# Final residual add and result write-out moved from the Vector engine to the Tensor and Scalar engines, with index-spread order and norm evacuation adjusted

A Trainium2 kernel in raw Bass, reviewed for correctness before it was run.

## The reference

~~~python
import numpy as np
import jax
import jax.numpy as jnp
def _softmax(x, axis=-1):
    return jax.nn.softmax(x, axis=axis)
def _gelu(x):
    return jax.nn.gelu(x, approximate=True)
def _silu(x):
    return jax.nn.silu(x)
def _sigmoid(x):
    return jax.nn.sigmoid(x)
def _layernorm(x, axis=-1, eps=1e-05):
    m = jnp.mean(x, axis=axis, keepdims=True)
    v = jnp.var(x, axis=axis, keepdims=True)
    return (x - m) / jnp.sqrt(v + eps)
def _scatter_add(tgt, idx, src, axis=0):
    return tgt.at[idx].add(src)
def _segment_sum(src, seg, n):
    return jax.ops.segment_sum(src, seg, n)
kernel_name = 'mk_gps_d1_gnn_r8_d6d706'
def setup_inputs(seed: int=0):
    np.random.seed(seed)
    _w = jnp.asarray
    def _rec_inputs():
        import jax
        import jax.numpy as jnp
        _gk = jax.random.key(seed)
        x = -0.0002117 + 1 * jax.random.normal(jax.random.fold_in(_gk, 1), (1250, 512), jnp.float32)
        _s = jax.random.randint(jax.random.fold_in(_gk, 2), (10000,), 0, 1250, jnp.int32)
        _d = jax.random.randint(jax.random.fold_in(_gk, 3), (10000,), 0, 1250, jnp.int32)
        _loop = jnp.arange(1250, dtype=jnp.int32)
        src = jnp.concatenate([_s, _d, _loop])
        dst = jnp.concatenate([_d, _s, _loop])
        _o = jnp.argsort(dst, stable=True)
        src = src[_o]
        dst = dst[_o]
        return (x, src, dst)
    x, src, dst = _rec_inputs()
    def _L0_gnn_setup():
        import jax, jax.numpy as jnp
        import numpy as np
        N_NODES = 6250
        N_EDGES = 187500
        D = 512
        LN_EPS = 1e-05
        def _layer_norm(x, gamma, beta):
            mu = jnp.mean(x, axis=-1, keepdims=True)
            var = jnp.mean(jnp.square(x - mu), axis=-1, keepdims=True)
            return (x - mu) * jax.lax.rsqrt(var + LN_EPS) * gamma + beta
        key = jax.random.key(seed)
        ks = jax.random.split(key, 8)
        scale = 1.0 / np.sqrt(D)
        return {'node_feature': jax.random.normal(ks[0], (N_NODES, D), dtype=jnp.float32), 'edge_index': jax.random.randint(ks[1], (2, N_EDGES), 0, N_NODES, dtype=jnp.int32), 'W_l': jax.random.uniform(ks[2], (D, D), jnp.float32, -scale, scale), 'b_l': jnp.zeros((D,), jnp.float32), 'W_r': jax.random.uniform(ks[3], (D, D), jnp.float32, -scale, scale), 'gamma': jnp.ones((D,), jnp.float32), 'beta': jnp.zeros((D,), jnp.float32)}
    _L0_gnn_all = _L0_gnn_setup()
    _L0_gnn_in = {k: v for k, v in _L0_gnn_all.items() if k in ('W_l', 'b_l', 'W_r', 'gamma', 'beta')}
    del _L0_gnn_all
    def _L0_mix_setup():
        import jax, jax.numpy as jnp
        import numpy as np
        NUM_HEADS = 16
        EPS = 1e-15
        key = jax.random.key(seed)
        k1, k2, k3, k4 = jax.random.split(key, 4)
        B, N, C = (4, 2048, 512)
        x = jax.random.normal(k1, (B, N, C), dtype=jnp.float32)
        qkv_weight = jax.random.normal(k2, (3 * C, C), dtype=jnp.float32) * 0.02
        proj_weight = jax.random.normal(k3, (C, C), dtype=jnp.float32) * 0.02
        proj_bias = jax.random.normal(k4, (C,), dtype=jnp.float32) * 0.02
        return {'x': x, 'qkv_weight': qkv_weight, 'proj_weight': proj_weight, 'proj_bias': proj_bias}
    _L0_mix_all = _L0_mix_setup()
    _L0_mix_in = {k: v for k, v in _L0_mix_all.items() if k in ('qkv_weight', 'proj_weight', 'proj_bias')}
    del _L0_mix_all
    def _L0_ffn_setup():
        import jax, jax.numpy as jnp
        import numpy as np
        B, S, D, O = (1, 256, 512, 512)
        H, QD, K, PK = (8, 256, 16, 256)
        N = PK * PK
        HALF = QD // 2
        def _l2norm(x):
            n = jnp.sqrt(jnp.sum(x * x, axis=-1, keepdims=True))
            return x / jnp.maximum(n, 1e-12)
        key = jax.random.key(seed)
        ks = jax.random.split(key, 9)
        return {'hidden_states': jax.random.normal(ks[0], (B, S, D), jnp.float32), 'Wq': jax.random.normal(ks[1], (H * QD, D), jnp.float32) * 0.02, 'bq': jnp.zeros((H * QD,), jnp.float32), 'ln_g': jnp.ones((QD,), jnp.float32), 'ln_b': jnp.zeros((QD,), jnp.float32), 'keys0': jax.random.normal(ks[2], (PK, HALF), jnp.float32) * 0.02, 'keys1': jax.random.normal(ks[3], (PK, HALF), jnp.float32) * 0.02, 'expert_down': jax.random.normal(ks[4], (N, D), jnp.float32) * 0.02, 'expert_up': jax.random.normal(ks[5], (N, O), jnp.float32) * 0.02}
    _L0_ffn_all = _L0_ffn_setup()
    _L0_ffn_in = {k: v for k, v in _L0_ffn_all.items() if k in ('Wq', 'bq', 'ln_g', 'ln_b', 'keys0', 'keys1', 'expert_down', 'expert_up')}
    del _L0_ffn_all
    return {'x': x, 'src': src, 'dst': dst, 'L0_gnn_W_l': _L0_gnn_in['W_l'], 'L0_gnn_b_l': _L0_gnn_in['b_l'], 'L0_gnn_W_r': _L0_gnn_in['W_r'], 'L0_gnn_gamma': _L0_gnn_in['gamma'], 'L0_gnn_beta': _L0_gnn_in['beta'], 'L0_mix_qkv_weight': _L0_mix_in['qkv_weight'], 'L0_mix_proj_weight': _L0_mix_in['proj_weight'], 'L0_mix_proj_bias': _L0_mix_in['proj_bias'], 'L0_ffn_Wq': _L0_ffn_in['Wq'], 'L0_ffn_bq': _L0_ffn_in['bq'], 'L0_ffn_ln_g': _L0_ffn_in['ln_g'], 'L0_ffn_ln_b': _L0_ffn_in['ln_b'], 'L0_ffn_keys0': _L0_ffn_in['keys0'], 'L0_ffn_keys1': _L0_ffn_in['keys1'], 'L0_ffn_expert_down': _L0_ffn_in['expert_down'], 'L0_ffn_expert_up': _L0_ffn_in['expert_up']}
def reference(x, src, dst, L0_gnn_W_l, L0_gnn_b_l, L0_gnn_W_r, L0_gnn_gamma, L0_gnn_beta, L0_mix_qkv_weight, L0_mix_proj_weight, L0_mix_proj_bias, L0_ffn_Wq, L0_ffn_bq, L0_ffn_ln_g, L0_ffn_ln_b, L0_ffn_keys0, L0_ffn_keys1, L0_ffn_expert_down, L0_ffn_expert_up):
    import jax
    import jax.numpy as jnp
    def _L0_gnn_ref(node_feature, edge_index, W_l, b_l, W_r, gamma, beta):
        import jax, jax.numpy as jnp
        import numpy as np
        N_NODES = 6250
        N_EDGES = 187500
        D = 512
        LN_EPS = 1e-05
        def _layer_norm(x, gamma, beta):
            mu = jnp.mean(x, axis=-1, keepdims=True)
            var = jnp.mean(jnp.square(x - mu), axis=-1, keepdims=True)
            return (x - mu) * jax.lax.rsqrt(var + LN_EPS) * gamma + beta
        n = node_feature.shape[0]
        residual = node_feature
        h = _layer_norm(node_feature, gamma, beta)
        src, dst = (edge_index[0], edge_index[1])
        summed = jax.ops.segment_sum(h[src], dst, num_segments=n)
        cnt = jax.ops.segment_sum(jnp.ones((src.shape[0],), h.dtype), dst, num_segments=n)
        mean = summed / jnp.maximum(cnt, 1.0)[:, None]
        out = mean @ W_l.T + b_l + h @ W_r.T
        out = jax.nn.relu(out)
        return out + residual
    def _L0_mix_ref(x, qkv_weight, proj_weight, proj_bias):
        import jax, jax.numpy as jnp
        import numpy as np
        NUM_HEADS = 16
        EPS = 1e-15
        B, N, C = x.shape
        H = NUM_HEADS
        D = C // H
        qkv = (x @ qkv_weight.T).reshape(B, N, 3, C)
        q = jax.nn.relu(qkv[:, :, 0]).reshape(B, N, H, D)
        k = jax.nn.relu(qkv[:, :, 1]).reshape(B, N, H, D)
        v = qkv[:, :, 2].reshape(B, N, H, D)
        qf = q.astype(jnp.float32)
        kf = k.astype(jnp.float32)
        vf = v.astype(jnp.float32)
        v_pad = jnp.concatenate([vf, jnp.ones_like(vf[..., :1])], axis=-1)
        vk = jnp.einsum('bnhc,bnhd->bhcd', v_pad, kf)
        vk_q = jnp.einsum('bnhd,bhcd->bnhc', qf, vk)
        proj_input = (vk_q[..., :-1] / (vk_q[..., -1:] + EPS)).astype(x.dtype).reshape(B, N, C)
        return proj_input @ proj_weight.T + proj_bias
    def _L0_ffn_ref(hidden_states, Wq, bq, ln_g, ln_b, keys0, keys1, expert_down, expert_up):
        import jax, jax.numpy as jnp
        import numpy as np
        B, S, D, O = (1, 256, 512, 512)
        H, QD, K, PK = (8, 256, 16, 256)
        N = PK * PK
        HALF = QD // 2
        def _l2norm(x):
            n = jnp.sqrt(jnp.sum(x * x, axis=-1, keepdims=True))
            return x / jnp.maximum(n, 1e-12)
        b, s, d = hidden_states.shape
        q = (hidden_states @ Wq.T + bq).reshape(b, s, H, QD)
        mu = jnp.mean(q, axis=-1, keepdims=True)
        var = jnp.mean((q - mu) ** 2, axis=-1, keepdims=True)
        q = (q - mu) / jnp.sqrt(var + 1e-05) * ln_g + ln_b
        q0, q1 = (q[..., :HALF], q[..., HALF:])
        s0 = jnp.einsum('bshq,eq->bshe', _l2norm(q0), _l2norm(keys0))
        s1 = jnp.einsum('bshq,eq->bshe', _l2norm(q1), _l2norm(keys1))
        sc0, ix0 = jax.lax.top_k(s0, K)
        sc1, ix1 = jax.lax.top_k(s1, K)
        cs = (sc0[..., :, None] + sc1[..., None, :]).reshape(b, s, H, K * K)
        ci = (ix0[..., :, None] + ix1[..., None, :]).reshape(b, s, H, K * K)
        fs, pos = jax.lax.top_k(cs, K)
        fi = jnp.take_along_axis(ci, pos, axis=-1)
        w = jax.nn.softmax(fs, axis=-1)
        down = expert_down[fi]
        up = expert_up[fi]
        inner = jnp.einsum('bsd,bshkd->bshk', hidden_states, down)
        act = jax.nn.gelu(inner, approximate=False)
        out = jnp.einsum('bshk,bshko->bso', act * w, up)
        return out
    edge_index = jnp.stack([src, dst])
    xn = _layernorm(x, axis=-1)
    x = x + _L0_gnn_ref(xn, edge_index, L0_gnn_W_l, L0_gnn_b_l, L0_gnn_W_r, L0_gnn_gamma, L0_gnn_beta) + _L0_mix_ref(xn[None], L0_mix_qkv_weight, L0_mix_proj_weight, L0_mix_proj_bias)[0]
    x = x + _L0_ffn_ref(_layernorm(x, axis=-1)[None], L0_ffn_Wq, L0_ffn_bq, L0_ffn_ln_g, L0_ffn_ln_b, L0_ffn_keys0, L0_ffn_keys1, L0_ffn_expert_down, L0_ffn_expert_up)[0]
    return x
_drawn_inputs = setup_inputs
def setup_inputs(seed=0):
    import zlib
    import numpy as np
    out = dict(_drawn_inputs(seed))
    spreads = {'L0_gnn_b_l': (0.0, 0.1),
     'L0_gnn_gamma': (1.0, 0.2),
     'L0_gnn_beta': (0.0, 0.278),
     'L0_ffn_bq': (0.0, 0.8),
     'L0_ffn_ln_g': (1.0, 0.6),
     'L0_ffn_ln_b': (0.0, 0.8)}
    factors = {'L0_mix_qkv_weight': 8.0,
     'L0_mix_proj_weight': 8.0,
     'L0_mix_proj_bias': 6.161,
     'L0_ffn_Wq': 8.0,
     'L0_ffn_keys0': 8.0,
     'L0_ffn_keys1': 8.0,
     'L0_ffn_expert_down': 8.0,
     'L0_ffn_expert_up': 8.0}
    for name, (base, spread) in spreads.items():
        noise = np.random.default_rng([zlib.crc32(name.encode()), seed]).standard_normal(out[name].shape)
        drawn = base * np.exp(spread * noise) if base else spread * noise
        out[name] = jnp.asarray(drawn.astype(out[name].dtype))
    for name, factor in factors.items():
        out[name] = (out[name] * factor).astype(out[name].dtype)
    return out
~~~

## The kernel before

This version passed the check below.

Parts that the change does not touch are left out, as marked.

~~~python
from contextlib import ExitStack
import concourse.bass as bass
from concourse import mybir
def build(nc, x, src, dst, W_l, b_l, W_r, gamma, beta, qkv_w, proj_w, proj_b,
          Wq, bq, ln_g, ln_b, keys0, keys1, e_down, e_up, out):
    dt = mybir.dt
    F32, F16, BF16, I32, U32 = dt.float32, dt.float16, dt.bfloat16, dt.int32, dt.uint32
    ALU = mybir.AluOpType
    ACT = mybir.ActivationFunctionType
    AX = mybir.AxisListType
    ds = bass.ds
    N, D = x.shape
    T = 125
    NT = N // T
    KC = D // 128
    E = src.shape[0]
    NC = E // T
    CH = NC // 2
    AB = 418
    AW = 3 * AB
    EPS = 1e-5
    EPS_DEN = 1e-15
    H, QD = 8, 256
    TK = 16
    NK = keys0.shape[0]
    ROWS = [TK // (i + 1) for i in range(TK)]
    OFF = [sum(ROWS[:i]) for i in range(TK)]
    C = sum(ROWS)
    PAIRS = ((0, 1), (1, 2), (2, 3), (3, 4), (4, 5), (5, 8), (8, 16))
    GC = 4
    GROUPS_MAX = -(-NC // GC)
    RING = 2
    LO, HI = 64, 8
    TP = 126
    WSCALE = 1024.0
    LOWEST = -3.0e38
    LEAST_NORM = 1e-12
    ctx = ExitStack()
    with ctx:
        def sb(name, shape, dtype=F32):
            return ctx.enter_context(nc.sbuf_tensor(name, shape, dtype))
        def sem(name):
            return ctx.enter_context(nc.semaphore(name))
        ps = ctx.enter_context(nc.psum_tensor("ps", [128, 8, 512], F32))
# ... lines 45 to 52 left out
        P = arena[0:T, 0:5120].rearrange("p (t d) -> p t d", d=D)
        R = arena[0:T, 5120:10240].rearrange("p (t d) -> p t d", d=D)
# ... lines 55 to 107 left out
        AT = side[0:T, 2 * AW:2 * AW + NT * T].rearrange("p (s t) -> p s t", s=NT)
# ... lines 109 to 143 left out
        GT = hT1[:, :, :]
# ... lines 145 to 184 left out
        GROUPS = [(rows(qkv_w, g), qkvT[:, :, 512 * g:512 * (g + 1)]) for g in range(3)]
        GROUPS += [(rows(W_l, 0), WlT), (rows(W_r, 0), WrT), (rows(proj_w, 0), projT)]
        EARLY = len(GROUPS)
        GROUPS += [(rows(Wq, g), WqT[:, :, 512 * g:512 * (g + 1)]) for g in range(4)]
        GROUPS += [(rows(e_down, 0), downT)]
        PREP_BANK = [0, 1, 3, 4]
        BUFFERS = [stage[:, 0, :, :], stage[:, 1, :, :], arena[:, 10240:12288].rearrange("p (o d) -> p o d", o=4),
                   arena[:, 12288:14336].rearrange("p (o d) -> p o d", o=4),
                   side[:, 0:2048].rearrange("p (o d) -> p o d", o=4)]
        BUFFER_OF = [0, 1, 2, 3, 0, 1, 0, 1, 4, 0, 1]
        def loads(g):
            return BUFFER_OF[:g + 1].count(BUFFER_OF[g])
        FROM_ONE = [
# ... lines 198 to 217 left out
        def _(sp):
# ... lines 219 to 229 left out
            load(1)
            sp.dma_start(xs[:, 0, :], x[0:T, :]).then_inc(x0_loaded, 16)
            for g in range(2, EARLY):
                load(g)
            sp.dma_start(xs[:, 1:NT, :], x[T:N, :].rearrange("(t p) d -> p t d", p=T)).then_inc(x_loaded, 16)
            for g in range(EARLY, EARLY + 3):
                load(g)
# ... lines 237 to 239 left out
            for g in range(EARLY + 3, len(GROUPS)):
                load(g)
            sp.dma_start(up[:, :, :], e_up[0:512, :].rearrange("(j p) d -> p j d", p=128)).then_inc(up_loaded, 16)
            with sp.Fori(0, NT) as i:
                sp.wait_ge(res_ready, i + 2)
                sp.dma_start(out[ds(i * T, T), :], res[:, :]).then_inc(stored, 16)
            sp.wait_ge(stored, 16 * NT + 1)
        @block.gpsimd
        def _(pool):
# ... lines 249 to 294 left out
            def stats(n, j):
                a = slice(2 * j, 2 * j + 2)
                pool.wait_ge(ssq_ready, n * 8 + (2 * j + 2))
                pool.sem_inc(sums_open, 1)
                nc.gpsimd.tensor_scalar(rs[:, a], ssq[:, a], EPS, None, ALU.add).then_inc(qvar_ready, 1)
                pool.wait_ge(qvar_ready, n * 4 + (j + 1))
                rsqrt(rs[:, a], qstat_ready)
# ... lines 302 to 305 left out
            def inverse_norms(n):
                pool.wait_ge(nvar_ready, n + 1)
                rsqrt(nrm[:, :], nrstd_ready)
            def index_sums(i):
# ... lines 310 to 318 left out
            def prologue():
# ... lines 320 to 327 left out
                inverse_norms(0)
            def iteration(i, p, n, n2):
                if n is not None:
                    stats(n, 0)
# ... lines 332 to 343 left out
        def _(act):
# ... lines 345 to 364 left out
            def transposed(i, u):
                act.wait_ge(hT_ps, i + 2)
                for k in range(KC):
                    nc.scalar.activation(hT[u][:, k, :], ps[:, 1, T * k:T * k + T], ACT.Identity,
                                         scale=gcol[:, k:k + 1], bias=bcol[:, k:k + 1])\
                        .then_inc(hT_ready, 1)
            def iteration1(i, u, more=True):
                act.wait_ge(mm_ready, i * 5 + 1)
                nc.scalar.activation(P[:, ds(i, 1), :], ps[0:T, 2:3, :], ACT.Copy).then_inc(p_out, 1)
                act.wait_ge(mm_ready, i * 5 + 3)
                act.wait_ge(kv_done, i + 1)
# ... lines 376 to 390 left out
            def mean_and_projection(p):
# ... lines 392 to 395 left out
                act.wait_ge(proj_ready, p + 2)
                nc.scalar.activation(projS, ps[0:T, 5, :], ACT.Copy).then_inc(proj_out, 1)
            def counts_out(m, b):
                act.wait_ge(AT_ps, m * 3 + (b + 2))
# ... lines 400 to 403 left out
            def iteration2(m, p, q):
# ... lines 405 to 414 left out
                act.wait_ge(pin_ready, m + 1)
                nc.scalar.activation(den, ps[:, 6, 0:4 * T].rearrange("p (g t) -> p g t", g=4), ACT.Copy,
                                     bias=EPS_DEN).then_inc(den_out, 1)
                counts_out(m, 2)
            tiles(act, iteration2, lambda: mean_and_projection(NT - 1))
            def queries_in(n):
                act.wait_ge(yT_ps, n + 1)
                nc.scalar.activation(yT, ps[:, 2, 0:4 * T].rearrange("p (k t) -> p k t", k=KC), ACT.Copy)\
                    .then_inc(yT_ready, 1)
            def square(n, j):
# ... lines 425 to 434 left out
            def affine(n, j):
# ... lines 436 to 442 left out
                last.then_inc(vT_ready, 1)
            def scores_out(n, j, cur):
                for h in (2 * j, 2 * j + 1):
                    if cur is not None:
                        act.wait_ge(topk_done, cur * 8 + (h + 1))
                    act.wait_ge(s_ps, n * 8 + (h + 2))
                    nc.scalar.activation(sc[:, h, :, :],
                                         ps[0:T, 3 + h % 2, :].rearrange("p (f e) -> p f e", f=2), ACT.Copy)\
                        .then_inc(sc_ready, 1)
            def activate(n, p):
                if p is not None:
                    act.wait_ge(G_ready, n)
                act.wait_ge(inner_ps, n + 1)
                act.sem_inc(gelu_open, 1)
                nc.scalar.activation(gelu2[:, ds(n % 2, 1), :], ps[:, 7:8, 0:4 * T], ACT.Gelu)\
                    .then_inc(gelu_ready, 1)
            def spread_sums(i, q):
                if q == 0:
                    act.wait_ge(ci_ready, i + 1)
                a = slice(2 * q, 2 * q + 2)
                nc.scalar.activation(cirep[:, a, :, :], ci[:, a, :].unsqueeze(3).to_broadcast([T, 2, C, TK]), ACT.Copy)\
                    .then_inc(cirep_ready, 1)
            def expert_weights_out(p):
                for b in range(2):
                    act.wait_ge(W_ps, p * 2 + (b + 1))
                    c = min(64, T - 64 * b)
                    nc.scalar.activation(W0[:, 64 * b:64 * b + c, :],
                                         ps[:, 5 + b, 0:8 * c].rearrange("p (t j) -> p t j", j=8)[:, :, 0:4],
                                         ACT.Copy, scale=1.0 / WSCALE).then_inc(W0_ready, 1)
            def scores(n, cur, p):
                affine(n, 0)
                scores_out(n, 0, cur)
                square(n, 2)
                affine(n, 1)
                normalize(n, 2)
                if cur is not None:
                    spread_sums(cur, 0)
                    spread_sums(cur, 1)
                scores_out(n, 1, cur)
                square(n, 3)
                affine(n, 2)
                normalize(n, 3)
                activate(n, p)
                scores_out(n, 2, cur)
                affine(n, 3)
                if cur is not None:
                    spread_sums(cur, 2)
                    spread_sums(cur, 3)
                scores_out(n, 3, cur)
            def prologue():
                queries_in(0)
                square(0, 0)
                square(0, 1)
                normalize(0, 0)
                normalize(0, 1)
                scores(0, None, None)
                queries_in(1)
                square(1, 0)
                square(1, 1)
            def iteration(i, p, n, n2):
                if n is not None:
                    normalize(n, 0)
                    normalize(n, 1)
                if p is not None:
                    expert_weights_out(p)
                if n is not None:
                    scores(n, i, p)
                else:
                    for q in range(4):
                        spread_sums(i, q)
                if n2 is not None:
                    queries_in(n2)
                if p is None:
                    act.wait_ge(iotas_ready, 1)
                act.wait_ge(exp_in, i + 1)
                nc.scalar.activation(fs[:, :, :], fs[:, :, :], ACT.Exp).then_inc(exp_out, 1)
                if n2 is not None:
                    square(n2, 0)
                act.wait_ge(wT_ps, i + 1)
                nc.scalar.activation(wh16[:, 0:T], ps[:, 7, 0:T], ACT.Copy, scale=WSCALE).then_inc(wh_ready, 1)
                if n2 is not None:
                    square(n2, 1)
            iterations(act, prologue, iteration)
            expert_weights_out(NT - 1)
        @block.vector
        def _(dve):
            def prep(g):
                for o in (0, 2):
                    dve.wait_ge(prep_tr, 4 * g + o + 1)
                    nc.vector.tensor_copy(GROUPS[g][1][:, :, 128 * o:128 * o + 128],
                                          ps[:, PREP_BANK[o], :].rearrange("p (k q) -> p k q", k=KC))\
                        .then_inc(prep_dve, 1)
            steps = [0]
            def step(ins):
                steps[0] += 1
                ins.then_inc(dve_step, 1)
                dve.wait_ge(dve_step, steps[0])
            def clear_steps(n):
                dve.wait_ge(dve_step, n)
                dve.sem_clear(dve_step)
            dve.wait_ge(edges_loaded, 32)
            step(nc.vector.tensor_copy(edge_f[:, :, :, :], edge_i[:, :, :, :]))
            nc.vector.tensor_reduce(ends[:, 0:2], edge_f[:, 1, :, :], AX.X, ALU.min)
            step(nc.vector.tensor_reduce(ends[:, 2:4], edge_f[:, 1, :, :], AX.X, ALU.max))
            nc.vector.tensor_copy(ends_b, ends[:, :].unsqueeze(2).to_broadcast([CH, 4, NT])).then_inc(edge_cast, 1)
            prep(0)
            dve.wait_ge(edge_tr, 1)
            nc.vector.tensor_copy(ecol[:, 0:2 * NC], ps[0:T, 7, 0:2 * NC])\
                .then_inc(ecol_ready, 1)
# ... lines 552 to 559 left out
            def both_norms(i):
                nc.vector.bn_stats(bn[:, 0, :], xs[:, ds(i, 1), :].rearrange("p a d -> p (a d)"))\
                    .then_inc(dve_step, 1)
                dve.wait_ge(dve_step, 1)
                nc.vector.bn_aggr(mv[:, 0, :], bn[:, 0, :]).then_inc(dve_step, 1)
                dve.wait_ge(dve_step, 2)
                nc.vector.tensor_scalar(rs[:, 0:1], mv[:, 0, 1:2], EPS, None, ALU.add)\
                    .then_inc(var1_ready, 1)
                dve.wait_ge(rstd1_ready, i * 2 + 1)
                dve.wait_ge(xnT_ps, i + 1)
                dve.wait_ge(xs_ready, i + 1)
                nc.vector.tensor_scalar(xn, xs[:, ds(i, 1), :].rearrange("p a d -> p (a d)"), mv[:, 0, 0:1],
                                        rs[:, 0:1], ALU.subtract, ALU.mult).then_inc(xn_ready, 1)
                dve.wait_ge(xn_ready, i + 1)
# ... lines 574 to 576 left out
                dve.wait_ge(dve_step, 4)
                nc.vector.tensor_scalar(rs[:, 1:2], mv[:, 1, 1:2], EPS, None, ALU.add)\
                    .then_inc(var1_ready, 1)
                dve.wait_ge(rstd1_ready, i * 2 + 2)
# ... lines 581 to 584 left out
            def transposed(i, u):
                dve.wait_ge(xnT_ps, i + 2)
                nc.vector.tensor_copy(xnT[:, u, :, :], ps[:, 0, 0:4 * T].rearrange("p (k t) -> p k t", k=KC))\
                    .then_inc(xnT_ready, 1)
            def iteration1(i, u, more=True):
                if more:
                    both_norms(i + 1)
# ... lines 592 to 604 left out
            step(nc.vector.tensor_reduce(kss[:, :], keysN[:, :, :], AX.X, ALU.add))
            nc.vector.tensor_scalar(kss[:, :], kss[:, :], LEAST_NORM ** 2, None, ALU.max).then_inc(kss_ready, 1)
            dve.wait_ge(bq_loaded, 16)
            step(nc.vector.memset(bq3[:, :], 0.0))
# ... lines 609 to 682 left out
            def attend(p):
                dve.wait_ge(A_out, p + 2)
                dve.wait_ge(mean_out, p + 1)
                nc.vector.tensor_scalar(cnt[:, 1:2], cnt[:, 0:1], 1.0, None, ALU.max).then_inc(dve_step, 1)
                dve.wait_ge(dve_step, 1)
                nc.vector.reciprocal(cnt[:, 1:2], cnt[:, 1:2]).then_inc(degree_ready, 1)
# ... lines 689 to 693 left out
            def sum_up(q, k=2):
# ... lines 695 to 698 left out
                nc.vector.scalar_tensor_tensor(out=gnn[:, :].unsqueeze(1), in0=gnn[:, :].unsqueeze(1), scalar=0.0,
                                               in1=xs[:, ds(q, 1), :], op0=ALU.max, op1=ALU.add).then_inc(dve_step, 1)
                dve.wait_ge(dve_step, k + 2)
                dve.wait_ge(proj_out, q + 2)
# ... lines 703 to 705 left out
                dve.sem_inc(scores_seen, 1)
                nc.vector.bn_stats(bn[:, 0, :], xs[:, ds(q, 1), :].rearrange("p a d -> p (a d)")).then_inc(dve_step, 1)
                dve.wait_ge(dve_step, k + 3)
                nc.vector.bn_aggr(mv[:, 0, :], bn[:, 0, :]).then_inc(dve_step, 1)
# ... lines 710 to 712 left out
            def iteration2(m, p, q):
# ... lines 714 to 718 left out
                if p is not None and q is None:
                    dve.wait_ge(prep_act, 2 * len(GROUPS))
                    dve.wait_ge(prep_dve, 2 * len(GROUPS))
                    nc.vector.tensor_reduce(wmean[:, :, :], WqT.rearrange("p k (h e) -> p k h e", h=H), AX.X, ALU.add)\
                        .then_inc(dve_step, 1)
                    dve.wait_ge(dve_step, 3)
# ... lines 725 to 729 left out
            def center_weights(ks):
                w = WqT.rearrange("p k (h e) -> p k h e", h=H)
                for k in ks:
                    last = nc.vector.tensor_tensor(w[:, k, :, :], w[:, k, :, :],
                                                   wmean[:, k, :].unsqueeze(2).to_broadcast([128, H, QD]), ALU.subtract)
                last.then_inc(Wq_centered, 1)
            def norm_x1(n, first=False):
                if not first:
                    dve.wait_ge(yT_ps, n)
                nc.vector.tensor_scalar(y, xs[:, ds(n, 1), :].rearrange("p a d -> p (a d)"), x1mean[:, ds(n, 1)],
                                        x1rstd[:, ds(n, 1)], ALU.subtract, ALU.mult).then_inc(y_ready, 1)
            def last_tiles():
# ... lines 742 to 747 left out
                dve.wait_ge(yrstd_ready, 1)
                norm_x1(0, True)
                sum_up(NT - 1, 0)
                clear_steps(4)
            tiles(dve, iteration2, last_tiles)
            count = [0]
            def done(ins):
                count[0] += 1
                ins.then_inc(dve_step, 1)
                return count[0]
            def need(k):
                dve.wait_ge(dve_step, k)
            def two_rounds(pairs):
                k = [done(nc.vector.max(v[:, 0:8], x)) for x, x2, v, p in pairs]
                k2 = []
                for (x, x2, v, p), kk in zip(pairs, k):
                    need(kk)
                    k2.append(done(nc.vector.match_replace(x2, v[:, 0:8], x, LOWEST)))
                    nc.vector.max_index(p[:, 0:8], v[:, 0:8], x)
                k = []
                for (x, x2, v, p), kk in zip(pairs, k2):
                    need(kk)
                    k.append(done(nc.vector.max(v[:, 8:16], x2)))
                for (x, x2, v, p), kk in zip(pairs, k):
                    need(kk)
                    last = nc.vector.max_index(p[:, 8:16], v[:, 8:16], x2)
                return last
            def sort_scores(i, h):
                dve.wait_ge(sc_ready, i * H + (h + 2))
                dve.sem_inc(scores_seen, 1)
                two_rounds([(sc[:, h, f, :], sc2[:, f, :], top[:, f, h, :], topi[:, f, h, :]) for f in range(2)])\
                    .then_inc(topk_done, 1)
            def norms_out(n):
                dve.wait_ge(nrm_ps, n * 4 + 5)
                need(done(nc.vector.tensor_copy(nrm[:, :], norms)))
                nc.vector.tensor_scalar(nrm[:, :], nrm[:, :], LEAST_NORM ** 2, None, ALU.max).then_inc(nvar_ready, 1)
            def pair_and_weigh(i, p, n, n2):
                dve.wait_ge(topk_done, i * H + H)
                nc.vector.tensor_copy(topif, topi).then_inc(topif_ready, 1)
                if n2 is not None:
                    norm_x1(n2)
                if p is not None:
                    finish(p)
                dve.wait_ge(nrstd_ready, i + 1)
                k = done(nc.vector.tensor_tensor(top, top, nrm[:, :].rearrange("p (f h) -> p f h", f=2).unsqueeze(3)
                                                 .to_broadcast([T, 2, H, TK]), ALU.mult))
                need(k)
                a, b = top[:, 0, :, :], top[:, 1, :, :]
                for i0, i1 in PAIRS:
                    w, m = ROWS[i0], i1 - i0
                    o = cs[:, :, OFF[i0]:OFF[i0] + m * w].rearrange("p h (i j) -> p h i j", j=w)
                    k = done(nc.vector.tensor_tensor(
                        o, a[:, :, i0:i1].unsqueeze(3).to_broadcast([T, H, m, w]),
                        b[:, :, 0:w].unsqueeze(2).to_broadcast([T, H, m, w]), ALU.add))
                need(k)
                for h2 in range(0, H, 2):
                    k = done(two_rounds([(cs[:, h, :], cs2[:, h % 2, :], fs[:, h, :], posi[:, h, :])
                                         for h in (h2, h2 + 1)]))
                need(k)
                k_pos = done(nc.vector.tensor_copy(posf, posi))
                k = done(nc.vector.tensor_copy(esum[:, :], fs[:, :, 0]))
                need(k)
                nc.vector.tensor_tensor(fs, fs, esum[:, :].unsqueeze(2).to_broadcast([T, H, TK]),
                                        ALU.subtract).then_inc(exp_in, 1)
                k = done(nc.vector.tensor_tensor(eq, posf.unsqueeze(2).to_broadcast([T, H, C, TK]),
                                                 iotaC.unsqueeze(1).to_broadcast([T, H, C, TK]), ALU.is_equal))
                need(k)
                for q in range(4):
                    g = slice(2 * q, 2 * q + 2)
                    dve.wait_ge(cirep_ready, i * 4 + (q + 1))
                    k = done(nc.vector.tensor_tensor(eq[:, g, :, :], eq[:, g, :, :], cirep[:, g, :, :], ALU.mult))
                need(k)
                for w, m in ((25, 25), (12, 12), (6, 6), (3, 3), (1, 1)):
                    k = done(nc.vector.tensor_tensor(eq[:, :, 0:w, :], eq[:, :, 0:w, :], eq[:, :, w:w + m, :], ALU.add))
                    need(k)
                k = done(nc.vector.tensor_tensor(eq[:, :, 0, :], eq[:, :, 0, :], eq[:, :, 2, :], ALU.add))
                need(k)
                k_fi = done(nc.vector.tensor_tensor(fi.rearrange("p (h r) -> p h r", h=H), eq[:, :, 0, :],
                                                    eq[:, :, 24, :], ALU.add))
                dve.wait_ge(exp_out, i + 1)
                k = done(nc.vector.tensor_reduce(esum[:, :], fs, AX.X, ALU.add))
                need(k)
                k = done(nc.vector.reciprocal(esum[:, :], esum[:, :]))
                need(k)
                nc.vector.tensor_tensor(fs, fs, esum[:, :].unsqueeze(2).to_broadcast([T, H, TK]),
                                        ALU.mult).then_inc(w_ready, 1)
                if n is not None:
                    norms_out(n)
                    sort_scores(n, 0)
                dve.wait_ge(wh_ready, i + 1)
                k = done(nc.vector.tensor_copy(lo_i[:, 0, :], ps[:, 7, 128:128 + T]))
                k_w = done(nc.vector.scalar_tensor_tensor(out=wl16[:, 0:T], in0=ps[:, 7, 0:T], scalar=WSCALE,
                                                          in1=wh16[:, 0:T], op0=ALU.mult, op1=ALU.subtract))
                need(k)
                k = done(nc.vector.tensor_single_scalar(lo_i[:, 1, :], lo_i[:, 0, :], LO - 1, ALU.bitwise_and))
                k_h = done(nc.vector.tensor_single_scalar(lo_i[:, 0, :], lo_i[:, 0, :], 6, ALU.logical_shift_right))
                need(k)
                k = done(nc.vector.tensor_copy(lo16[:, 0:T], lo_i[:, 1, :]))
                need(k_h)
                k_h = done(nc.vector.tensor_copy(hi16[:, 0:T], lo_i[:, 0, :]))
                need(k)
                nc.vector.tensor_tensor(Lh, lo16.unsqueeze(1).to_broadcast([128, LO, TP]), iotaL, ALU.is_equal)
                need(k_h)
                k = done(nc.vector.tensor_tensor(Hh[:, 2, :, :], hi16.unsqueeze(1).to_broadcast([128, HI, TP]),
                                                 iotaH, ALU.is_equal))
                need(k)
                for s, w in ((0, wh16), (1, wl16)):
                    last = nc.vector.tensor_tensor(Hh[:, s, :, :], Hh[:, 2, :, :],
                                                   w.unsqueeze(1).to_broadcast([128, HI, TP]), ALU.mult)
                last.then_inc(onehot3, 1)
            def apply_weights(p):
                dve.wait_ge(W0_ready, p * 2 + 2)
                for b2 in range(2):
                    c = min(64, T - 64 * b2)
                    k = done(nc.vector.scalar_tensor_tensor(
                        out=W0[:, 64 * b2:64 * b2 + c, :],
                        in0=ps[:, 5 + b2, 0:8 * c].rearrange("p (t j) -> p t j", j=8)[:, :, 4:8],
                        scalar=1.0 / WSCALE, in1=W0[:, 64 * b2:64 * b2 + c, :], op0=ALU.mult, op1=ALU.add))
                need(k)
                dve.wait_ge(gelu_ready, p + 1)
                nc.vector.tensor_tensor(GT, W0.rearrange("p t j -> p j t"),
                                        gelu2[:, ds(p % 2, 1), :].rearrange("p a (j t) -> p (a j) t", t=T),
                                        ALU.mult).then_inc(G_ready, 1)
            def finish(p):
                dve.wait_ge(out_ps, p + 1)
                dve.wait_ge(stored, p * 16 + 1)
                nc.vector.tensor_tensor(res[:, :].unsqueeze(1), xs[:, ds(p, 1), :], ps[0:T, 7:8, :], ALU.add)\
                    .then_inc(res_ready, 1)
            def prologue():
                done(nc.vector.tensor_copy(iotaL, iotaN[:, 0:LO].unsqueeze(2).to_broadcast([128, LO, TP])))
                done(nc.vector.tensor_copy(iotaC, iotaN[0:T, 0:C].unsqueeze(2).to_broadcast([T, C, TK])))
                dve.wait_ge(yrstd_ready, 2)
                for a in (lo16, hi16, wh16, wl16):
                    last = nc.vector.memset(a, 0.0)
                last.then_inc(iotas_ready, 1)
                dve.wait_ge(iotas_ready, 1)
                sort_scores(0, 0)
                norm_x1(1)
                for h in range(1, H):
                    sort_scores(0, h)
                norms_out(0)
                clear_steps(count[0])
                count[0] = 0
            def iteration(i, p, n, n2):
                for h in range(1, H):
                    if p is not None:
                        sort_scores(i, h)
                    if p is not None and h == 4:
                        apply_weights(p)
                pair_and_weigh(i, p, n, n2)
                clear_steps(count[0])
                count[0] = 0
            iterations(dve, prologue, iteration)
            apply_weights(NT - 1)
            finish(NT - 1)
        @block.tensor
        def _(pe):
            def prep(g):
                b = BUFFER_OF[g]
                pe.wait_ge(stage_loaded[b], 16 * loads(g))
                for o in range(4):
                    if g > 0:
                        pe.wait_ge(prep_act if o % 2 else prep_dve, 2 * g + o // 2 - 1)
                    for k in range(KC):
                        last = nc.tensor.transpose(ps[:, PREP_BANK[o], 128 * k:128 * k + 128],
                                                   BUFFERS[b][:, o, 128 * k:128 * k + 128], ident[:, :])
                    last.then_inc(prep_tr, 1)
            pe.wait_ge(consts_ready, 1)
            pe.wait_ge(edge_cast, 1)
            for s in range(2):
                for h in range(2):
                    last = nc.tensor.transpose(ps[0:T, 7, NC * s + CH * h:NC * s + CH * h + CH], edge_f[:, s, h, :],
                                               ident[0:CH, 0:CH])
            last.then_inc(edge_tr, 1)
            for n in range(4):
                last = nc.tensor.transpose(ps[0:NT, 6, CH * n:CH * n + CH], ends_b[:, n, :], ident[0:CH, 0:CH])
            last.then_inc(ends_tr, 1)
            for g in range(EARLY):
                prep(g)
            pe.wait_ge(prep_act, 2 * EARLY)
            pe.wait_ge(prep_dve, 2 * EARLY)
            pe.wait_ge(ends_out, 1)
            nc.tensor.matmul(ps[:, 5, :], zero16[:, 0:128], zero16[:, :], start=True, stop=False)
            nc.tensor.matmul(ps[:, 6, 0:4], zero16[:, 0:128], zero16[:, 0:4], start=True, stop=False)
            def transposes(i):
                pe.wait_ge(xn_ready, i + 1)
                pe.wait_ge(xnT_ready, i + 1)
                for k in range(KC):
                    last = nc.tensor.transpose(ps[:, 0, T * k:T * k + T], xn[:, 128 * k:128 * k + 128],
                                               ident[0:T, 0:T])
                last.then_inc(xnT_ps, 1)
                pe.wait_ge(xh_ready, i + 1)
                pe.wait_ge(hT_ready, i * 4 + 1)
                for k in range(KC):
                    last = nc.tensor.transpose(ps[:, 1, T * k:T * k + T], xh[:, 128 * k:128 * k + 128],
                                               ident[0:T, 0:T])
                last.then_inc(hT_ps, 1)
            def product(bank, lhs, w):
# ... lines 946 to 948 left out
                last.then_inc(mm_ready, 1)
            def iteration1(i, u, more=True):
                pe.wait_ge(hT_ready, i * 4 + 5)
                pe.wait_ge(v_out, i + 1)
# ... lines 953 to 992 left out
            nc.tensor.matmul(ps[:, 5, :], zero16[:, 0:128], zero16[:, :], start=False, stop=True)
            nc.tensor.matmul(ps[:, 6, 0:4], zero16[:, 0:128], zero16[:, 0:4], start=False, stop=True).then_inc(kv_closed, 1)
            pe.wait_ge(q_out, NT + 1)
            pe.wait_ge(k_out, NT + 1)
# ... lines 997 to 1071 left out
            def queries(n, j):
                pe.wait_ge(qh_ready, n * 8 + max(2 * j - 2, 0) + 1)
                for k in range(KC):
                    nc.tensor.matmul(ps[0:T, j % 2, :], yT[:, k, :], WqT[:, k, 512 * j:512 * j + 512],
                                     start=(k == 0), stop=False)
                nc.tensor.matmul(ps[0:T, j % 2, :], onesb[:, :], bq3[:, 512 * j:512 * j + 512], start=False,
                                 stop=True).then_inc(q_ps, 1)
            def head(n):
                pe.wait_ge(y_ready, n + 1)
# ... lines 1081 to 1087 left out
            def transpose_queries(n, j):
                pe.wait_ge(qh_ready, n * 8 + (2 * j + 3))
                pe.wait_ge(vT_ready, n * 4 + (j + 1))
                for f in range(2):
                    for h in range(2):
                        c0 = QD * (2 * j + h) + 128 * f
                        last = nc.tensor.transpose(ps[:, 2, T * (2 * f + h):T * (2 * f + h) + T],
                                                   qh[:, c0:c0 + 128], ident[0:T, 0:T])
                last.then_inc(tr_ps, 1)
            def scores(n, j):
                pe.wait_ge(vT_ready, n * 4 + (j + 2))
                for h in range(2):
                    hh = 2 * j + h
                    pe.wait_ge(sc_ready, n * 8 + (max(hh - 1, 0) + 1))
                    for f in range(2):
                        last = nc.tensor.matmul(ps[0:T, 3 + h, NK * f:NK * f + NK], vT[:, f, h, :], knT[:, f, :],
                                                start=True, stop=True)
                    last.then_inc(s_ps, 1)
            def query_norms(n, j):
                pe.wait_ge(v2_ready, n * 4 + (j + 2))
                for h in range(2):
                    for f in range(2):
                        c = H * f + 2 * j + h
                        last = nc.tensor.matmul(norms[:, c:c + 1], v2[:, f, h, :], ones[:, :], start=True,
                                                stop=True)
                last.then_inc(nrm_ps, 1)
            def inner(n, cur, p):
                if p is not None:
                    pe.wait_ge(res_ready, n)
                elif cur is not None:
                    pe.wait_ge(gelu_ready, n)
                for b in range(4):
# ... lines 1120 to 1122 left out
                last.then_inc(inner_ps, 1)
            def body(n, cur, p):
                transpose_queries(n, 0)
                queries(n, 2)
                scores(n, 0)
                if cur is not None:
                    pe.wait_ge(nvar_ready, n)
                if p is not None:
                    pe.wait_ge(G_ready, p + 2)
                query_norms(n, 0)
                transpose_queries(n, 1)
                if p is not None:
                    output(p)
                queries(n, 3)
                scores(n, 1)
                query_norms(n, 1)
                transpose_queries(n, 2)
                inner(n, cur, p)
                scores(n, 2)
                query_norms(n, 2)
                transpose_queries(n, 3)
                scores(n, 3)
                query_norms(n, 3)
            def expert_weights(p):
                pe.wait_ge(onehot3, p + 1)
                pe.wait_ge(G_ready, p + 1)
                for t in range(T):
                    for g in range(2):
                        last = nc.tensor.matmul(ps[64 * g:64 * g + 64, 5 + t // 64, 8 * (t % 64):8 * (t % 64) + 8],
                                                Lh[:, :, t], Hh[:, 0:2, g:HI:2, t], start=True, stop=True)
                    if t == 63 or t == T - 1:
                        last.then_inc(W_ps, 1)
            def output(p):
                pe.wait_ge(G_ready, p + 2)
                for j in range(4):
                    last = nc.tensor.matmul(ps[0:T, 7, :], GT[:, j, :], up[:, j, :], start=(j == 0), stop=(j == 3))
                last.then_inc(out_ps, 1)
            def prologue():
                head(0)
                queries(0, 1)
                body(0, None, None)
                head(1)
                queries(1, 1)
            def iteration(i, p, n, n2):
                if p is not None:
                    pe.wait_ge(nvar_ready, i + 1)
                    expert_weights(p)
                if n is not None:
                    body(n, i, p)
                elif p is not None:
                    output(p)
                if n2 is not None:
                    head(n2)
                pe.wait_ge(w_ready, i + 1)
                if n is not None:
                    pe.wait_ge(gelu_ready, n + 1)
                else:
                    pe.wait_ge(res_ready, i + 1)
                nc.tensor.transpose(ps[:, 7, 0:T], fs.rearrange("p h r -> p (h r)"), ident[0:T, 0:T])
                nc.tensor.transpose(ps[:, 7, 128:128 + T], fi, ident[0:T, 0:T]).then_inc(wT_ps, 1)
                if n2 is not None:
                    queries(n2, 1)
            iterations(pe, prologue, iteration)
            expert_weights(NT - 1)
            output(NT - 1)
_INS = ["x", "src", "dst", "L0_gnn_W_l", "L0_gnn_b_l", "L0_gnn_W_r", "L0_gnn_gamma", "L0_gnn_beta",
        "L0_mix_qkv_weight", "L0_mix_proj_weight", "L0_mix_proj_bias", "L0_ffn_Wq", "L0_ffn_bq", "L0_ffn_ln_g",
        "L0_ffn_ln_b", "L0_ffn_keys0", "L0_ffn_keys1", "L0_ffn_expert_down", "L0_ffn_expert_up"]
def kernel(**inputs):
# ... lines 1192 to 1194 left out
    from concourse.bass_utils import run_bass_kernel_spmd as _run
    nc = _bacc.Bacc("TRN2", target_bir_lowering=False, num_devices=1)
    arrays, args = {}, []
    for name in _INS:
        a = _np.ascontiguousarray(inputs[name])
        arrays[f"in_{name}"] = a
        args.append(nc.dram_tensor(f"in_{name}", a.shape, _mybir.dt.from_np(a.dtype), kind="ExternalInput").ap())
    args.append(nc.dram_tensor("out", inputs["x"].shape, _mybir.dt.float32, kind="ExternalOutput").ap())
# ... lines 1203 to 1206 left out
~~~

## The change

The change takes work off the Vector engine, which is the busiest in the expert phase. The residual `xs` tile is added inside the PSUM accumulation of `output(p)` by an identity matmul, so `finish(p)` becomes a plain ScalarE copy of bank 7 into `res`, placed where ScalarE has slack. The norm evacuation drops its separate copy by applying the floor directly to the PSUM operand. One `spread_sums` call moves ahead of the Gelu, so that it fills the wait for `inner`.

~~~diff
--- before.py
+++ after.py
@@ -468,26 +468,33 @@
                     c = min(64, T - 64 * b)
                     nc.scalar.activation(W0[:, 64 * b:64 * b + c, :],
                                          ps[:, 5 + b, 0:8 * c].rearrange("p (t j) -> p t j", j=8)[:, :, 0:4],
                                          ACT.Copy, scale=1.0 / WSCALE).then_inc(W0_ready, 1)
+            def finish(p):
+                act.wait_ge(out_ps, p + 1)
+                act.wait_ge(stored, p * 16 + 1)
+                nc.scalar.activation(res[:, :], ps[0:T, 7, :], ACT.Copy).then_inc(res_ready, 1)
             def scores(n, cur, p):
                 affine(n, 0)
                 scores_out(n, 0, cur)
                 square(n, 2)
                 affine(n, 1)
                 normalize(n, 2)
+                if p is not None:
+                    finish(p)
                 if cur is not None:
                     spread_sums(cur, 0)
                     spread_sums(cur, 1)
                 scores_out(n, 1, cur)
                 square(n, 3)
                 affine(n, 2)
                 normalize(n, 3)
+                if cur is not None:
+                    spread_sums(cur, 2)
                 activate(n, p)
                 scores_out(n, 2, cur)
                 affine(n, 3)
                 if cur is not None:
-                    spread_sums(cur, 2)
                     spread_sums(cur, 3)
                 scores_out(n, 3, cur)
             def prologue():
                 queries_in(0)
@@ -507,8 +514,9 @@
                     expert_weights_out(p)
                 if n is not None:
                     scores(n, i, p)
                 else:
+                    finish(p)
                     for q in range(4):
                         spread_sums(i, q)
                 if n2 is not None:
                     queries_in(n2)
@@ -523,8 +531,9 @@
                 if n2 is not None:
                     square(n2, 1)
             iterations(act, prologue, iteration)
             expert_weights_out(NT - 1)
+            finish(NT - 1)
         @block.vector
         def _(dve):
             def prep(g):
                 for o in (0, 2):
@@ -778,17 +787,14 @@
                 two_rounds([(sc[:, h, f, :], sc2[:, f, :], top[:, f, h, :], topi[:, f, h, :]) for f in range(2)])\
                     .then_inc(topk_done, 1)
             def norms_out(n):
                 dve.wait_ge(nrm_ps, n * 4 + 5)
-                need(done(nc.vector.tensor_copy(nrm[:, :], norms)))
-                nc.vector.tensor_scalar(nrm[:, :], nrm[:, :], LEAST_NORM ** 2, None, ALU.max).then_inc(nvar_ready, 1)
-            def pair_and_weigh(i, p, n, n2):
+                nc.vector.tensor_scalar(nrm[:, :], norms, LEAST_NORM ** 2, None, ALU.max).then_inc(nvar_ready, 1)
+            def pair_and_weigh(i, n, n2):
                 dve.wait_ge(topk_done, i * H + H)
                 nc.vector.tensor_copy(topif, topi).then_inc(topif_ready, 1)
                 if n2 is not None:
                     norm_x1(n2)
-                if p is not None:
-                    finish(p)
                 dve.wait_ge(nrstd_ready, i + 1)
                 k = done(nc.vector.tensor_tensor(top, top, nrm[:, :].rearrange("p (f h) -> p f h", f=2).unsqueeze(3)
                                                  .to_broadcast([T, 2, H, TK]), ALU.mult))
                 need(k)
@@ -867,13 +873,8 @@
                 dve.wait_ge(gelu_ready, p + 1)
                 nc.vector.tensor_tensor(GT, W0.rearrange("p t j -> p j t"),
                                         gelu2[:, ds(p % 2, 1), :].rearrange("p a (j t) -> p (a j) t", t=T),
                                         ALU.mult).then_inc(G_ready, 1)
-            def finish(p):
-                dve.wait_ge(out_ps, p + 1)
-                dve.wait_ge(stored, p * 16 + 1)
-                nc.vector.tensor_tensor(res[:, :].unsqueeze(1), xs[:, ds(p, 1), :], ps[0:T, 7:8, :], ALU.add)\
-                    .then_inc(res_ready, 1)
             def prologue():
                 done(nc.vector.tensor_copy(iotaL, iotaN[:, 0:LO].unsqueeze(2).to_broadcast([128, LO, TP])))
                 done(nc.vector.tensor_copy(iotaC, iotaN[0:T, 0:C].unsqueeze(2).to_broadcast([T, C, TK])))
                 dve.wait_ge(yrstd_ready, 2)
@@ -893,14 +894,13 @@
                     if p is not None:
                         sort_scores(i, h)
                     if p is not None and h == 4:
                         apply_weights(p)
-                pair_and_weigh(i, p, n, n2)
+                pair_and_weigh(i, n, n2)
                 clear_steps(count[0])
                 count[0] = 0
             iterations(dve, prologue, iteration)
             apply_weights(NT - 1)
-            finish(NT - 1)
         @block.tensor
         def _(pe):
             def prep(g):
                 b = BUFFER_OF[g]
@@ -1154,10 +1154,11 @@
                         last.then_inc(W_ps, 1)
             def output(p):
                 pe.wait_ge(G_ready, p + 2)
                 for j in range(4):
-                    last = nc.tensor.matmul(ps[0:T, 7, :], GT[:, j, :], up[:, j, :], start=(j == 0), stop=(j == 3))
-                last.then_inc(out_ps, 1)
+                    nc.tensor.matmul(ps[0:T, 7, :], GT[:, j, :], up[:, j, :], start=(j == 0), stop=False)
+                nc.tensor.matmul(ps[0:T, 7, :], ident[0:T, 0:T], xs[:, ds(p, 1), :].rearrange("p a d -> p (a d)"),
+                                 start=False, stop=True).then_inc(out_ps, 1)
             def prologue():
                 head(0)
                 queries(0, 1)
                 body(0, None, None)
~~~

## The check

The check is the build for the chip, then a run in the instruction-level simulator with its race detector on. The run must end, and the outputs must be finite and agree with the reference within bounds. The ways it can end:

A. it passes
B. a data race: two accesses to the same memory (SBUF, PSUM or DRAM) that nothing orders, a PSUM bank conflict among them
C. a semaphore race: a wait that different increments can meet, or an increment or clear that is not ordered with a wait and can change what the wait sees
D. deadlock or hang: instructions wait on each other for ever, whether the build finds the cycle, the simulator stops, or the run times out
E. NaN or inf turns up in an output or on the way
F. wrong values: finite, but they differ from the reference by more than the check allows
G. a read of memory that was never written or still holds another tile's data, or an access out of bounds
H. the build refuses the kernel: no space, an operand or instruction that the hardware rules do not allow, or a check of the builder such as low-precision accumulation
I. the chip stops the program with an error

## The review, before the run

The hidden helper `iterations` is read as running i = 0..9 with p = i-1, n = i+1, n2 = i+2, with None at the ends. The existing wait constants agree with that.

**Deadlock around the new ACT wait.** `finish(p)` waits `out_ps, p + 1`.
- In `body`, PE issues `output(p)` right after `transpose_queries(n, 1)`. That needs `qh_ready` n*8+5 (`normalize(n, 1)`) and `vT_ready` n*4+2 (`affine(n, 0)`), both earlier on ACT.
- `output`'s own wait, `G_ready, p + 2`, was already passed before `query_norms(n, 0)`. It comes from DVE's `apply_weights(p)`, which needs `W0_ready` (ACT, earlier in the iteration) and an old Gelu.
- PE needs nothing that ACT issues after `finish`.
- In the last iteration ACT takes the `else: finish(p)` branch and PE takes `elif p is not None: output(p)`. The final pair is `output(NT - 1)` and `finish(NT - 1)`.

**Counts.** `res_ready` starts at one, as SP's `i + 2` implies, and gets ten increments.
- `inner` waits n = p+2, which is `finish(p)`.
- The last PE iteration waits i+1 = 10, which is `finish(8)`. SP's last wait is 11.
- `out_ps` reaches 10, and `finish(9)` needs 10.
- `stored` needs p*16+1, which is p completed stores over the base of one.

**PSUM bank 7.** Users in the expert phase are `output`, `inner`, and the weight and index transposes.
- Output to inner: ACT's copy increments `res_ready`, and PE waits for it before `inner`.
- Inner to transposes: `gelu_ready, n + 1`.
- Transposes to the next output: DVE's bank 7 reads precede `apply_weights`, hence `G_ready`. ACT's read is covered by `wh_ready`.
- While ACT copies, PE uses banks 1 to 4 and `norms`, then stops at `inner`.

**Ordering DVE lost by no longer waiting `out_ps`.** This is the place most worth distrust. `GT` is rewritten by `apply_weights(p+1)`, and the old DVE `finish(p)` proved that PE had read it. A path remains: PE `out_ps` → ACT `finish(p)` → ACT `expert_weights_out(p+1)` → `W0_ready` → DVE `dve.wait_ge(W0_ready, p * 2 + 2)`. `Lh` and `Hh` are covered by `W_ps` → `W0_ready` from `apply_weights(p)`, before they are rewritten. The next `y` tile has its own `yT_ps` wait.

**PE reading `xs`.** The last writer is DVE `sum_up`, closed by `clear_steps(4)`. PE's `G_ready` wait is far downstream of it, and nothing visible writes `xs` later.

**`res`.** ACT writes after `stored`; SP reads after `res_ready`. There is one DMA in flight.

**Identity matmul.**
- `ident[0:T, 0:T]` is [125,125] and `xs[:, ds(p, 1), :]` flattens to [125,512]. The output is the same [0:125] × 512 region, one bank.
- Only j=0 has `start=True`, and only the identity matmul has `stop=True`.
- `xs` and `up` are loaded by non-casting SP DMAs from fp32, and `ident` serves fp32 transposes, so dtypes agree.
- Unit weights in fp32 reproduce `xs` closely. The dynamic slice is the one DVE used; its use on PE is a small build risk.

**`norms_out`.** `tensor_scalar` reads one PSUM operand with the shape the copy had. `nrm_ps` n*4+5 means `query_norms(n, 3)` finished. The earlier reader of `nrm` is closed by `need(k)`, and the pool's write by `nrstd_ready`. `nvar_ready` now fires on the instruction that reads `norms`, so PE's waits still protect it. The dropped `done` lowers the Python count and `clear_steps(count[0])` together.

**`spread_sums(cur, 2)` earlier.** The `ci_ready` wait at q=0 already precedes it, and it orders the write after DVE's previous reads of `cirep`. The increments keep the order 0, 1, 2, 3.

**Numerics.** The addition is the same, with only the summation order changed. Bank 7 is fully written before ACT reads it.

Chances: A 88%, B 4%, C 2%, D 2%, E 0.5%, F 1%, G 0.5%, H 1.5%, I 0.5%.

Forecast: A.

## The result

The version passed the check.

## Why

The version passed. The bodies of `iterations` and `FROM_ONE` are left out above. The trips (p = i-1, n = i+1, n2 = i+2) and the starting values are inferred from the waits, which fit together.

**The wait added to ScalarE.** In `scores(n, cur, p)`, `finish(p)` follows `normalize(n, 2)` and waits `out_ps, p + 1`. PE reaches `output(p)` after `transpose_queries(n, 1)`. That call needs `qh_ready` at n*8+5 and `vT_ready` at n*4+2, from `normalize(n, 1)` and `affine(n, 0)`, both earlier on ScalarE.

`output(p)` also needs `G_ready` at p+2, from `apply_weights(p)` on DVE. Before that, DVE runs `sort_scores(i, 1)` to `sort_scores(i, 4)`. The last of these waits `sc_ready` at i*8+6, raised when ScalarE handled tile i's scores, one trip earlier. `W0_ready` comes from `expert_weights_out(p)`, issued before `scores`. PE also passes `query_norms(n, 0)` first, which waits `v2_ready`; its producer is left out above. No edge shown leads back to work after `finish(p)`, and the pass shows that none exists. By the waits shown, a `finish(p)` placed just ahead of `affine(n, 1)` would close no cycle either (not run). Placed ahead of `affine(n, 0)`, it would close a cycle, since PE needs that step before `output(p)` (not run).

**Bank 7.** PE's `inner` waits `res_ready, n`. With a start of one, `finish(p)` brings the count to p+2 = n. The transposes wait `gelu_ready, n + 1`, and in the last trip `res_ready, i + 1` = 10, which is `finish(8)`. DVE's bank 7 reads come before the next `apply_weights`, so `G_ready` covers them before `output`.

The five matmuls form one group: `start=(j == 0)` opens it and only the identity matmul has `stop=True`. That matmul also carries `.then_inc(out_ps, 1)`. Left on the fourth matmul, the increment would let ScalarE read bank 7 while PE was still adding `xs` (not run). The Trainium skill's page "PSUM — Partial Sum Buffer" says that only a group's first matmul should clear the written bits. `start=True` on the identity matmul would overwrite the expert sum (not run).

**Orderings that DVE used to get from `out_ps`.** `apply_weights(p + 1)` rewrites `GT`, which PE's `output(p)` reads. DVE no longer waits on `out_ps`. ScalarE waits on it in `finish(p)`, later issues `expert_weights_out(p + 1)`, and raises `W0_ready`, on which DVE waits. A second path is PE's own order: `output(p)` precedes `expert_weights(p + 1)`, whose `W_ps` gates the same `W0_ready`. `Lh` and `Hh` are covered by `W_ps`, `W0_ready` and `apply_weights(p)` before they are rewritten.

**`xs` on PE.** `last_tiles` ends in `sum_up(NT - 1, 0)` and `clear_steps(4)`. Every `G_ready` increment that `output` needs comes later from DVE. No visible line writes `xs` afterwards.

**`res`.** ScalarE waits `stored, p * 16 + 1` before writing. SP waits `res_ready, i + 2` before its store. Ten increments come from ten `finish` calls: tiles 0 to 7 in `scores`, 8 in the `else` branch, 9 after the loop. Omitting either of the last two would leave SP waiting (not run).

**`norms_out`.** `nvar_ready` now fires on the instruction that reads `norms`, so PE's `pe.wait_ge(nvar_ready, n)` still protects that region. The old reader of `nrm` is closed by `need(k)`. The step count falls with the dropped `done`, and `clear_steps(count[0])` follows it.

**`spread_sums(cur, 2)`.** The wait on `ci_ready` at q = 0 still precedes it, as it already did for q = 1. If `index_sums`, whose body is left out, waits `topif_ready`, it also implies that DVE is past the previous trip. The increments stay in the order 0, 1, 2, 3.

The pass does not show whether any time was gained, how close the values are, or which ordering path for `GT` the race detector relied on.

## On a chip

Nothing shown ran on a chip. The bank 7 hand-offs rest on the semaphores in the code. Nothing shown says how exactly an fp32 identity matmul returns `xs` on silicon.

## The review in hindsight

The forecast was right. The step that decided it was the section on orderings DVE lost: it asked what the removed `out_ps` wait had protected, and found a replacement for `GT` through `finish(p)`, `expert_weights_out(p+1)` and `W0_ready`. A second path for `GT`, through `W_ps`, went unmentioned; it strengthens the result.

Two steps were thinner than they read. The deadlock section said that `apply_weights(p)` "needs `W0_ready` (ACT, earlier in the iteration) and an old Gelu". It left out the four `sort_scores` calls that DVE runs first. Their `sc_ready` counts come from ScalarE's previous trip, so the conclusion stands, but a cycle could have hidden there. The line "so dtypes agree" did not cover `GT`, a view of `hT1` whose dtype is not printed. The pass shows that the build accepted the group.

The dynamic slice of `xs` on PE was fairly listed as a small build risk, and the build accepted it.

## What to carry to other kernels

When work moves to another engine, list what the removed wait protected besides its own operands, and find another path for each buffer. For the wait that is added, walk the whole chain behind it, including the in-order work that each engine does first, and check that nothing in the chain comes later on the waiting engine. When a matmul is appended to an accumulation group, move the stop flag and the completion increment to it, and leave the start flag on the first.
